# A change to a kernel

A Trainium2 kernel in raw Bass. Each change is traced through the code before it is run; then its result is given, and at the end why.

## The inputs

The reference program's inputs, by name, type and shape:

~~~text
L0_attn_x: float32 [8, 512, 128]
L0_attn_norm_w: float32 [128]
L0_attn_x_proj_w: float32 [136, 128]
L0_attn_dt_proj_w: float32 [128, 8]
L0_attn_dt_proj_b: float32 [128]
L0_attn_A_log: float32 [128, 64]
L0_attn_D: float32 [128]
L0_attn_out_proj_w: float32 [128, 128]
L0_ffn_w_gate: float32 [8, 128]
L0_ffn_W1: float32 [8, 128, 512]
L0_ffn_b1: float32 [8, 512]
L0_ffn_W2: float32 [8, 512, 128]
L0_ffn_b2: float32 [8, 128]
~~~

## The kernel

This version passes the check below. Parts that the changes do not touch are left out, as marked.

~~~python
# ... lines 1 to 3 stand in the diff
ALU = mybir.AluOpType
ACT = mybir.ActivationFunctionType
AXIS_X = mybir.AxisListType.X
F32 = mybir.dt.float32
BF16 = mybir.dt.bfloat16
P = 128
DIM = 128
STATE = 64
CHUNK = 64
TOK = 512
TILES = TOK // P
CHUNKS = TOK // CHUNK
DT_RANK = 8
EXPERTS = 8
HID = 512
KT = HID // P
C_GROUP = 32
C_GROUPS = STATE // C_GROUP
PARTS = 3
GROUP = 8
GROUPS = STATE // GROUP
QUARTER = 16
QUARTERS = STATE // QUARTER
BLOCK = 16
BLOCKS = TOK // BLOCK
PAIRS = P // BLOCK
PLANES = 4
GELU_RING = 4
# ... lines 32 to 38 stand in the diff
    eng.wait_ge(sem, count)
def sandwich_kernel(nc, x, norm_w, x_proj_wT, dt_proj_wT, dt_proj_b, A_log, D, out_proj_wT,
                    w_gateT, W1, b1, W2, b2, ident_in, earlier_in, out):
    B = x.shape[0]
    x_dram = x.rearrange("b (j p) d -> b p j d", p=P)
    out_dram = out.rearrange("b (j p) d -> b p j d", p=P)
    b_planes = [nc.dram_tensor(f"b_planes{i}", [PLANES, QUARTERS, BLOCK, BLOCKS * QUARTER], BF16, kind="Internal").ap()
                for i in range(2)]
    with ExitStack() as ctx:
        def sb(name, shape, dt=F32):
            return ctx.enter_context(nc.sbuf_tensor(name, shape, dt))
# ... lines 50 to 55 left out
        select = sb("select", [PARTS * C_GROUP, C_GROUP], BF16)
        earlier = sb("earlier", [P, EXPERTS, EXPERTS])
        minus_half = sb("minus_half", [P, TILES])
# ... lines 59 to 63 left out
        a_exp = sb("a_exp", [P, STATE])
        a_neg = sb("a_neg", [P, STATE])
        d_skip = sb("d_skip", [P, 1])
        w_out = sb("w_out", [P, DIM])
        w_gate = sb("w_gate", [P, EXPERTS])
        w_up = sb("w_up", [P, EXPERTS, HID])
        b_up = sb("b_up", [P, EXPERTS, KT])
# ... lines 71 to 87 stand in the diff
        rms = sb("rms", [P, TILES])
        rstd_rms = sb("rstd_rms", [P, TILES])
# ... lines 90 to 96 stand in the diff
        gate_e = sb("gate_e", [P, TILES, EXPERTS])
        gate_s = sb("gate_s", [P, TILES])
        gate_r = sb("gate_r", [P, TILES])
        gate_p = sb("gate_p", [P, TILES, EXPERTS])
        above = sb("above", [P, TILES, EXPERTS, EXPERTS])
        tied = sb("tied", [P, TILES, EXPERTS, EXPERTS])
        rank = sb("rank", [P, TILES, EXPERTS])
        combine = sb("combine", [P, TILES, EXPERTS])
        ffn_acc = sb("ffn_acc", [P, TILES, DIM])
        ffn_ln = attn_ln
        out_tile = sb("out_tile", [P, TILES, DIM])
        xnT = sb("xnT", [P, TOK])
        soft_pos = sb("soft_pos", [P, TOK])
        soft_abs = sb("soft_abs", [P, TOK])
        low = soft_abs[0:DT_RANK, :]
        xn_blocks = soft_pos
        combineT = soft_pos[0:EXPERTS, :]
        rest = sb("rest", [P, TOK])
        c_hi = sb("c_hi", [STATE, TOK], BF16)
        c_mid = sb("c_mid", [STATE, TOK], BF16)
        c_lo = sb("c_lo", [STATE, TOK], BF16)
        c_parts = [[sb(f"c_parts{i}_{g}", [PARTS * C_GROUP, TOK], BF16) for g in range(C_GROUPS)] for i in range(2)]
        b_part = [sb(f"b_part{s}", [P, QUARTERS, TILES, QUARTER], BF16) for s in range(PARTS)]
        u_part = [sb(f"u_part{s}", [P, TILES, DIM], BF16) for s in range(PARTS)]
        u_rows = sb("u_rows", [P, BLOCKS, DIM], BF16)
        b_spread = [sb(f"b_spread{i}", [P, BLOCK, BLOCKS, QUARTER], BF16) for i in range(2)]
        delta = [sb(f"delta{i}", [P, TOK]) for i in range(2)]
        delta_x = sb("delta_x", [P, TOK])
        decay = [sb(f"decay{i}", [P, CHUNKS * GROUP * CHUNK]) for i in range(2)]
        state = [sb(f"state{i}", [P, CHUNKS * GROUP * CHUNK]) for i in range(2)]
        term = [sb(f"term{i}", [P, TOK]) for i in range(4)]
        y_acc = [sb(f"y_acc{i}", [P, TOK]) for i in range(2)]
        z2T = sb("z2T", [P, TOK])
        hidden = [sb(f"hidden{i}", [P, TOK]) for i in range(GELU_RING)]
        drive = [bank(f"drive{i}") for i in range(2)]
        c_rows = [bank(f"c_rows{i}") for i in range(2)]
        h_bank = [bank(f"h_bank{i}") for i in range(2)]
        y_bank = bank("y_bank")
        misc = bank("misc")
        misc_tok = misc[:, :].rearrange("p (j d) -> p j d", j=TILES)
# ... lines 137 to 142 left out
        ffn_in = sem("ffn_in")
        decay_zeroed = sem("decay_zeroed")
# ... lines 145 to 150 left out
        in_stats = sem("in_stats")
        in_halves = sem("in_halves")
        in_moments = sem("in_moments")
        in_var = sem("in_var")
        in_rstd = sem("in_rstd")
        in_rstd2 = sem("in_rstd2")
        in_rstd2v = sem("in_rstd2v")
        in_rms_e = sem("in_rms_e")
        in_rms = sem("in_rms")
        in_scales = sem("in_scales")
        z_ready = sem("z_ready")
# ... lines 162 to 170 left out
        c_parts_in = sem("c_parts_in")
# ... lines 172 to 178 left out
        u_hi_ready = sem("u_hi_ready")
        u_rest_ready = sem("u_rest_ready")
        u_mid_ready = sem("u_mid_ready")
        u_lo_ready = sem("u_lo_ready")
        u_rows_in = sem("u_rows_in")
        spread_in = [sem(f"spread_in{i}") for i in range(2)]
# ... lines 185 to 191 left out
        delta_ready = sem("delta_ready")
        drive_input_ready = sem("drive_input_ready")
        drive_shown = sem("drive_shown")
        c_shown = sem("c_shown")
        decay_ready = sem("decay_ready")
        scanned = sem("scanned")
        term_ready = sem("term_ready")
        term_added = sem("term_added")
        attn_ready = sem("attn_ready")
        attn_stats = sem("attn_stats")
        attn_halves = sem("attn_halves")
        attn_moments = sem("attn_moments")
        attn_var = sem("attn_var")
        attn_rstd = sem("attn_rstd")
        attn_normed = sem("attn_normed")
        mid_sum = sem("mid_sum")
        mid_stats = sem("mid_stats")
        mid_halves = sem("mid_halves")
        mid_moments = sem("mid_moments")
        mid_var = sem("mid_var")
        mid_rstd = sem("mid_rstd")
        z2_ready = sem("z2_ready")
        z2_turned = sem("z2_turned")
        z2T_ready = sem("z2T_ready")
        gate_shown = sem("gate_shown")
        gate_max_ready = sem("gate_max_ready")
        gate_l_ready = sem("gate_l_ready")
        gate_e_ready = sem("gate_e_ready")
# ... lines 220 to 234 left out
        expert_added = sem("expert_added")
        ffn_stats = sem("ffn_stats")
        ffn_halves = sem("ffn_halves")
        ffn_moments = sem("ffn_moments")
        ffn_var = sem("ffn_var")
        ffn_rstd = sem("ffn_rstd")
        ffn_normed = sem("ffn_normed")
# ... lines 242 to 254 stand in the diff
        @block.sync
        def _(sp):
            sp.dma_start(x_in[0][:, :, :], x_dram[0]).then_inc(x_loaded[0], 16)
            sp.dma_start(ident[:, :], ident_in).then_inc(weights_in, 16)
            for s in range(PARTS):
                sp.dma_start(ident3[C_GROUP * s:C_GROUP * (s + 1), :], ident_in[0:C_GROUP, 0:C_GROUP]).then_inc(weights_in, 16)
# ... lines 261 to 270 left out
            def spread(g, par, k, only=range(BLOCK)):
                for t in only:
                    planes = b_planes[par][:, k, t, :].rearrange("(a s) x -> a s x", a=1).to_broadcast([2, PLANES, BLOCKS * QUARTER])
                    sp.dma_start(b_spread[k % 2][t:P:BLOCK, t, :, :].rearrange("s q n -> s (q n)"),
                                 planes).then_inc(spread_in[k % 2], 16)
# ... lines 276 to 295 left out
            spread(0, 0, 0)
            sp.wait_ge(u_lo_ready, 1)
            u_rows_of(0)
            spread(0, 0, 1)
            sp.dma_start(w_up[:, :, :], W1.rearrange("e p h -> p e h")).then_inc(ffn_in, 16)
            sp.dma_start(b_up[:, :, :], b1).then_inc(ffn_in, 16)
# ... lines 302 to 309 stand in the diff
                                 ).then_inc(x_loaded[1 - par], 16)
                if scan:
# ... lines 312 to 318 stand in the diff
                    sp.wait_ge(u_lo_ready, b + 2)
# ... lines 320 to 378 stand in the diff
            nc.scalar.activation(a_exp[:, :], a_log[:, :], ACT.Exp).then_inc(a_exp_done, 1)
            act.wait_ge(a_exp_done, 1)
            nc.scalar.mul(a_neg[:, :], a_exp[:, :], -1.0).then_inc(a_ready, 1)
            def prep(g, par, at):
# ... lines 383 to 417 left out
                if at == 7:
                    act.wait_ge(soft_split, g + 1)
                    nc.scalar.activation(soft_abs[:, :], misc[:, :], ACT.Abs, bias=b_dt[:, :]).then_inc(abs_ready, 1)
                    act.wait_ge(abs_ready, g + 1)
                    nc.scalar.activation(soft_abs[:, :], soft_abs[:, :], ACT.Exp, scale=-1.0).then_inc(soft_exp_ready, 1)
                    act.wait_ge(soft_exp_ready, g + 1)
# ... lines 424 to 430 stand in the diff
                    act.wait_ge(h_shown, unit + 1)
                    if e > 0:
# ... lines 433 to 490 stand in the diff
            pe.wait_ge(select_built, 1)
            def block_tokens(tile, j):
                return tile[:, j * P:(j + 1) * P]
            def prep(g, at, after_post):
                if at == 0:
                    pe.wait_ge(z_ready, g + 1)
# ... lines 497 to 500 left out
                    for j in range(TILES):
                        last = nc.tensor.transpose(misc[:, j * P:(j + 1) * P], zn_tok[:, j, :], ident[:, :])
# ... lines 503 to 526 left out
                if at == 6:
# ... lines 528 to 530 left out
                    for j in range(TILES):
                        last = nc.tensor.transpose(misc[:, j * P:(j + 1) * P], block_tokens(delta_x, j), ident[:, :])
# ... lines 533 to 564 stand in the diff
                        pe.wait_ge(hidden_ready, unit - 1)
                    nc.tensor.matmul(h_bank[k % 2][:, :], w_up[:, e, k * P:(k + 1) * P], z2T[:, :],
                                     start=True, stop=True).then_inc(h_shown, 1)
                def down(e, k):
                    unit = f * EXPERTS * KT + e * KT + k
                    pe.wait_ge(hidden_ready, unit + 1)
                    if k == 0 and e > 0:
                        pe.wait_ge(expert_added, f * EXPERTS + e)
                    for j in range(TILES):
                        last = nc.tensor.matmul(y_tok[:, j, :], hidden[k % GELU_RING][:, j * P:(j + 1) * P],
# ... lines 575 to 641 stand in the diff
                last = nc.vector.memset(decay[i][:, :], 0.0)
            last.then_inc(decay_zeroed, 1)
            for i in range(2):
# ... lines 645 to 681 stand in the diff
                    nc.vector.tensor_tensor(rest[0:STATE, :], misc[0:STATE, :], c_hi[:, :], ALU.subtract).then_inc(c_rest_ready, 1)
                if at == 3:
                    dve.wait_ge(c_mid_ready, g + 1)
                    nc.vector.tensor_tensor(c_lo[:, :], rest[0:STATE, :], c_mid[:, :], ALU.subtract).then_inc(c_lo_ready, 1)
# ... lines 686 to 711 left out
                if at == 9:
                    dve.wait_ge(u_mid_ready, g + 1)
                    nc.vector.tensor_tensor(u_part[2][:, :, :], rest_tok, u_part[1][:, :, :],
                                            ALU.subtract).then_inc(u_lo_ready, 1)
            prep(0, 0, 0, 0)
            dve.wait_ge(weights_in, 16 * WEIGHTS)
            nc.vector.tensor_copy(select[:, :], ident3[:, :]).then_inc(select_built, 1)
# ... lines 719 to 770 stand in the diff
                        nc.vector.reciprocal(gate_r[:, :], gate_s[:, :]).then_inc(gate_r_ready, 1)
                        dve.wait_ge(gate_r_ready, f + 1)
                        nc.vector.tensor_tensor(gate_p[:, :, :], gate_e[:, :, :],
                                                gate_r[:, :].rearrange("p (j a) -> p j a", a=1)
                                                .to_broadcast([P, TILES, EXPERTS]), ALU.mult).then_inc(gate_p_ready, 1)
                        dve.wait_ge(gate_p_ready, f + 1)
                        for j in range(TILES):
# ... lines 778 to 780 left out
                            last = nc.vector.tensor_tensor(tied[:, j, :, :], other, this, ALU.is_equal)
# ... lines 782 to 797 left out
                def add_expert(e):
                    dve.wait_ge(y_added, f * EXPERTS * KT + (e + 1) * KT)
                    dve.wait_ge(ffn_acc_set, f + 1)
                    if e > 0:
                        dve.wait_ge(expert_added, f * EXPERTS + e)
                    for j in range(TILES):
                        last = nc.vector.scalar_tensor_tensor(out=ffn_acc[:, j, :], in0=y_tok[:, j, :],
# ... lines 805 to 840 stand in the diff
    import numpy as np
    import concourse.bacc as bacc
    from concourse.bass_utils import run_bass_kernel_spmd
# ... lines 844 to 863 left out
~~~

## The check

Each version is built for the chip and then run in the instruction-level simulator with its race detector on. The run must end, and the outputs must be finite and agree with the reference within bounds. A version can fail by a data race, a semaphore race, a deadlock, NaN or inf, wrong values, a read of memory that it has not written, or a refusal by the build. The simulator fills memory that was never written with NaN and refuses most reads of bytes that still belong to an earlier tile.

## Change 1, to the kernel above

~~~diff
--- before.py
+++ after.py
@@ -1,3 +1,4 @@
+from collections import namedtuple
 from contextlib import ExitStack
 import concourse.bass as bass
 from concourse import mybir
@@ -32,7 +33,12 @@
 LN_EPS = 1e-5
 RMS_EPS = 1e-6
 STEPS = STATE + GROUP
-EXPERT_AT = [GROUP * (e + 1) + 1 for e in range(EXPERTS)]
+FIRST = GROUP
+EXPERT_AT = [4, 12, 21, 29, 37, 46, 54, 62]
+UP_AT = (0, 1, 3, 4)
+DOWN_AT = (5, 6, 7, 8)
+ADD_AT = 8
+Moments = namedtuple("Moments", "stats mean_sum mean_gap squares mean gap_part within var var_eps rstd")
 def wait_for(eng, sem, count):
     if isinstance(count, int) and count <= 0:
         return
@@ -71,17 +77,12 @@
         w_down = sb("w_down", [P, EXPERTS, KT, DIM])
         b_down = sb("b_down", [EXPERTS, DIM])
         x_in = [sb(f"x_in{i}", [P, TILES, DIM]) for i in range(2)]
-        stats = sb("stats", [P, TILES, 6])
-        mean_sum = sb("mean_sum", [P, TILES])
-        mean_gap = sb("mean_gap", [P, TILES])
-        squares = sb("squares", [P, TILES])
-        mean = sb("mean", [P, TILES])
-        gap_part = sb("gap_part", [P, TILES])
-        within = sb("within", [P, TILES])
-        var = sb("var", [P, TILES])
         rms_eps = sb("rms_eps", [P, TILES])
-        var_eps = sb("var_eps", [P, TILES])
-        rstd = sb("rstd", [P, TILES])
+        def moments(name):
+            return Moments(*[sb(f"{name}_{part}", [P, TILES, 6] if part == "stats" else [P, TILES])
+                             for part in Moments._fields])
+        row_moments = moments("row")
+        ffn_moments_of = moments("ffn")
         rms_t = sb("rms_t", [P, TILES])
         rms_v = sb("rms_v", [P, TILES])
         rms_e = sb("rms_e", [P, TILES])
@@ -90,7 +91,7 @@
         z_tok = sb("z_tok", [P, TILES, DIM])
         zn_tok = sb("zn_tok", [P, TILES, DIM])
         attn_ln = sb("attn_ln", [P, TILES, DIM])
-        x_mid = sb("x_mid", [P, TILES, DIM])
+        x_mid = [sb(f"x_mid{i}", [P, TILES, DIM]) for i in range(2)]
         z2_tok = zn_tok
         gate_max = sb("gate_max", [P, TILES])
         gate_l = sb("gate_l", [P, TILES, EXPERTS])
@@ -242,13 +243,14 @@
         out_ready = sem("out_ready")
         out_stored = sem("out_stored")
         block = ctx.enter_context(nc.Block())
-        def beats(eng, beat):
-            beat(0, 0, 0, post=False)
+        def beats(eng, start, beat):
+            start(0, 0)
+            beat(0, 0, 0, ffn=False)
             with eng.Fori(1, B // 2) as i:
                 beat(2 * i - 1, i - 1, 1)
                 beat(2 * i, i, 0)
-            beat(B - 1, B // 2 - 1, 1, prep=False)
-            beat(B, B // 2, 0, scan=False, prep=False)
+            beat(B - 1, B // 2 - 1, 1, more=False)
+            beat(B, B // 2, 0, scan=False, more=False)
         WEIGHTS = 13
         U_LOADS = 7
         SPREAD_LOADS = BLOCK
@@ -302,8 +304,10 @@
             for e in range(EXPERTS):
                 sp.dma_start(w_down[:, e, :, :], W2[e].rearrange("(k p) d -> p k d", p=P)).then_inc(ffn_in, 16)
             sp.dma_start(b_down[:, :], b2).then_inc(ffn_in, 16)
-            def beat(b, half, par, post=True, scan=True, prep=True):
-                if post and prep:
+            def start(b, par):
+                pass
+            def beat(b, half, par, ffn=True, scan=True, more=True):
+                if ffn and more:
                     nxt = b + 1 if isinstance(b, int) else sp.snap(b + 1)
                     sp.wait_ge(mid_sum, b)
                     sp.dma_start(x_in[1 - par][:, :, :], x_dram[bass.ds(nxt, 1)].rearrange("a p j d -> (a p) j d")
@@ -312,7 +316,7 @@
                     for k in range(2, QUARTERS):
                         sp.wait_ge(drive_shown, b * STATE + (k - 1) * QUARTER)
                         spread(b, par, k)
-                if prep:
+                if more:
                     c_parts_of(b + 1, 1 - par)
                     b_planes_of(b + 1, 1 - par)
                     sp.wait_ge(b_stored, 16 * PLANES * QUARTERS * (b + 2))
@@ -320,59 +324,58 @@
                     spread(b + 1, 1 - par, 0)
                     sp.wait_ge(drive_shown, (b + 1) * STATE)
                     u_rows_of(b + 1)
-                    spread(b + 1, 1 - par, 1, range(BLOCK - 1))
-                if post:
+                    spread(b + 1, 1 - par, 1, range(BLOCK if isinstance(b, int) and b == 0 else BLOCK - 1))
+                if ffn:
                     done = b - 1 if isinstance(b, int) else sp.snap(b - 1)
                     sp.wait_ge(out_ready, b)
                     sp.dma_start(out_dram[bass.ds(done, 1)].rearrange("a p j d -> (a p) j d"), out_tile[:, :, :]
                                  ).then_inc(out_stored, 16)
                     sp.wait_ge(out_stored, 16 * b)
-                if prep:
+                if more and ffn:
                     spread(b + 1, 1 - par, 1, range(BLOCK - 1, BLOCK))
-            beats(sp, beat)
+            beats(sp, start, beat)
         FFN_LOADS = 3 + EXPERTS
+        PREP_AT = (5, 9, 25, 28, 34, 37, 43, 47, 52, 55)
         @block.gpsimd
         def _(pool):
             nc.gpsimd.memset(rms_eps[:, :], RMS_EPS)
             nc.gpsimd.memset(minus_half[:, :], -0.5).then_inc(half_set, 1)
             pool.wait_ge(half_set, 1)
+            def power(m, var_sem, rstd_sem, count):
+                pool.wait_ge(var_sem, count)
+                nc.gpsimd.tensor_tensor(m.rstd[:, :], m.var_eps[:, :], minus_half[:, :], ALU.pow).then_inc(rstd_sem, 1)
             def prep_rstd(g):
-                pool.wait_ge(in_var, g + 1)
-                nc.gpsimd.tensor_tensor(rstd[:, :], var_eps[:, :], minus_half[:, :], ALU.pow).then_inc(in_rstd, 1)
+                m = row_moments
+                power(m, in_var, in_rstd, g + 1)
                 pool.wait_ge(in_rstd, g + 1)
-                nc.gpsimd.tensor_tensor(rms_t[:, :], rstd[:, :], rstd[:, :], ALU.mult).then_inc(in_rstd2, 1)
+                nc.gpsimd.tensor_tensor(rms_t[:, :], m.rstd[:, :], m.rstd[:, :], ALU.mult).then_inc(in_rstd2, 1)
                 pool.wait_ge(in_rstd2, g + 1)
-                nc.gpsimd.tensor_tensor(rms_v[:, :], rms_t[:, :], var[:, :], ALU.mult).then_inc(in_rstd2v, 1)
+                nc.gpsimd.tensor_tensor(rms_v[:, :], rms_t[:, :], m.var[:, :], ALU.mult).then_inc(in_rstd2v, 1)
                 pool.wait_ge(in_rstd2v, g + 1)
                 nc.gpsimd.tensor_tensor(rms_e[:, :], rms_v[:, :], rms_eps[:, :], ALU.add).then_inc(in_rms_e, 1)
                 pool.wait_ge(in_rms_e, g + 1)
                 nc.gpsimd.tensor_tensor(rms[:, :], rms_e[:, :], minus_half[:, :], ALU.pow).then_inc(in_rms, 1)
                 pool.wait_ge(in_rms, g + 1)
-                nc.gpsimd.tensor_tensor(rstd_rms[:, :], rms[:, :], rstd[:, :], ALU.mult).then_inc(in_scales, 1)
+                nc.gpsimd.tensor_tensor(rstd_rms[:, :], rms[:, :], m.rstd[:, :], ALU.mult).then_inc(in_scales, 1)
             prep_rstd(0)
-            def beat(b, half, par, post=True, scan=True, prep=True):
-                f = b - 1
+            def start(b, par):
+                pass
+            def beat(b, half, par, ffn=True, scan=True, more=True):
                 if scan:
                     pool.wait_ge(skip_ready, b + 1)
-                if post:
-                    pool.wait_ge(attn_var, f + 1)
-                    nc.gpsimd.tensor_tensor(rstd[:, :], var_eps[:, :], minus_half[:, :], ALU.pow).then_inc(attn_rstd, 1)
-                    pool.wait_ge(mid_var, f + 1)
-                    nc.gpsimd.tensor_tensor(rstd[:, :], var_eps[:, :], minus_half[:, :], ALU.pow).then_inc(mid_rstd, 1)
-                for n in range(STATE if scan else 0):
-                    if scan:
+                    for n in range(STATE):
                         done = b * STATE + n
                         pool.wait_ge(term_ready, done + 1)
                         wait_for(pool, term_added, done)
                         nc.gpsimd.tensor_tensor(y_acc[par][:, :], y_acc[par][:, :], term[n % 4][:, :],
                                                 ALU.add).then_inc(term_added, 1)
-                    if prep and n == 3:
-                        prep_rstd(b + 1)
-                if post:
-                    pool.wait_ge(ffn_var, f + 1)
-                    nc.gpsimd.tensor_tensor(rstd[:, :], var_eps[:, :], minus_half[:, :],
-                                            ALU.pow).then_inc(ffn_rstd, 1)
-            beats(pool, beat)
+                        if more and n == PREP_AT[0] + 1:
+                            prep_rstd(b + 1)
+                    power(row_moments, attn_var, attn_rstd, b + 1)
+                    power(row_moments, mid_var, mid_rstd, b + 1)
+                if ffn:
+                    power(ffn_moments_of, ffn_var, ffn_rstd, b)
+            beats(pool, start, beat)
         @block.scalar
         def _(act):
             act.wait_ge(weights_in, 16 * WEIGHTS)
@@ -424,7 +427,20 @@
                     nc.scalar.activation(soft_abs[:, :], soft_abs[:, :], ACT.Ln, bias=1.0).then_inc(soft_ready, 1)
             for at in range(10):
                 prep(0, 0, at)
-            def beat(b, half, par, post=True, scan=True, prep_=True):
+            def decays(r, par, g, first, last):
+                for n in range(GROUP * g + first, GROUP * g + last):
+                    out = decay[g % 2][:, :].rearrange("p (c n t) -> p c n t", n=GROUP, t=CHUNK)
+                    nc.scalar.activation(out[:, :, n % GROUP, 1:CHUNK],
+                                         delta[par][:, :].rearrange("p (c t) -> p c t", t=CHUNK)[:, :, 1:CHUNK],
+                                         ACT.Exp, scale=a_neg[:, n:n + 1]).then_inc(decay_ready, 1)
+            def start(b, par):
+                act.wait_ge(delta_ready, b + 1)
+                act.wait_ge(decay_zeroed, 1)
+                decays(b, par, 0, 0, GROUP)
+                decays(b, par, 1, 0, GROUP)
+            prep_at = (16, 19, 24, 27, 33, 35, 41, 44, 50, 53)
+            decays_at = (0, 8, 16, 24, 32, 40, 49, 57)
+            def beat(b, half, par, ffn=True, scan=True, more=True):
                 f = b - 1
                 def gelu(e, k):
                     unit = f * EXPERTS * KT + e * KT + k
@@ -433,58 +449,43 @@
                         act.wait_ge(y_added, unit + 1 - GELU_RING)
                     nc.scalar.activation(hidden[k % GELU_RING][:, :], h_bank[k % 2][:, :], ACT.Gelu,
                                          bias=b_up[:, e, k:k + 1]).then_inc(hidden_ready, 1)
-                if scan:
-                    act.wait_ge(delta_ready, b + 1)
-                if post:
+                if ffn:
                     act.wait_ge(ffn_in, 16 * FFN_LOADS)
-                def decays(g, first, last):
-                    for n in range(GROUP * g + first, GROUP * g + last):
-                        out = decay[g % 2][:, :].rearrange("p (c n t) -> p c n t", n=GROUP, t=CHUNK)
-                        nc.scalar.activation(out[:, :, n % GROUP, 1:CHUNK],
-                                             delta[par][:, :].rearrange("p (c t) -> p c t", t=CHUNK)[:, :, 1:CHUNK],
-                                             ACT.Exp, scale=a_neg[:, n:n + 1]).then_inc(decay_ready, 1)
-                behind = {3: (1,), 4: (3,), 5: (5,), 6: (7,), 7: (9,)}
-                at_end = {2: (0,), 3: (2,), 4: (4,), 5: (6,), 6: (8,)}
-                if scan:
-                    if not (isinstance(b, int) and b == 0):
-                        act.wait_ge(scanned, b * STATE - GROUP)
-                    else:
-                        act.wait_ge(decay_zeroed, 1)
-                    decays(0, 0, GROUP)
-                for period in range(GROUPS + 1):
-                    more = scan and period + 1 < GROUPS
-                    if more:
-                        if period > 0:
-                            act.wait_ge(scanned, b * STATE + period * GROUP)
-                        elif not (isinstance(b, int) and b == 0):
-                            act.wait_ge(scanned, b * STATE)
-                        if post and period == 1:
-                            act.wait_ge(gate_l_ready, f + 1)
-                            nc.scalar.activation(gate_e[:, :, :], gate_l[:, :, :], ACT.Exp).then_inc(gate_e_ready, 1)
-                        decays(period + 1, 0, 3)
-                    elif post and period == 1:
+                for pos in range(STEPS):
+                    for j, at in enumerate(decays_at):
+                        first = 2 * (pos - at)
+                        if first not in range(0, GROUP, 2):
+                            continue
+                        if j + 2 < GROUPS and scan:
+                            g = j + 2
+                            if first == 0:
+                                act.wait_ge(scanned, b * STATE + GROUP * (g - 1))
+                            decays(b, par, g, first, first + 2)
+                        elif j + 2 >= GROUPS and more:
+                            g = j + 2 - GROUPS
+                            if first == 0 and g == 0:
+                                act.wait_ge(delta_ready, b + 2)
+                            if first == 0:
+                                act.wait_ge(scanned, (b + 1) * STATE + GROUP * (g - 1))
+                            decays(b + 1, 1 - par, g, first, first + 2)
+                    if ffn and pos == 1:
+                        act.wait_ge(z2_turned, f + 1)
+                        nc.scalar.copy(z2T[:, :], misc[:, :]).then_inc(z2T_ready, 1)
+                    if ffn and pos == 3:
                         act.wait_ge(gate_l_ready, f + 1)
                         nc.scalar.activation(gate_e[:, :, :], gate_l[:, :, :], ACT.Exp).then_inc(gate_e_ready, 1)
-                    if post and period > 0:
+                    if more and pos in prep_at:
+                        prep(b + 1, 1 - par, prep_at.index(pos))
+                    if ffn and pos in EXPERT_AT:
                         for k in range(KT):
-                            gelu(period - 1, k)
-                    if prep_:
-                        for at in behind.get(period, ()):
-                            prep(b + 1, 1 - par, at)
-                    if more:
-                        decays(period + 1, 3, GROUP)
-                    if prep_:
-                        for at in at_end.get(period, ()):
-                            prep(b + 1, 1 - par, at)
-                    if post and period == 0:
-                        act.wait_ge(z2_turned, f + 1)
-                        nc.scalar.copy(z2T[:, :], misc[:, :]).then_inc(z2T_ready, 1)
-                    if post and period == 1:
+                            gelu(EXPERT_AT.index(pos), k)
+                    if ffn and pos == 8:
                         act.wait_ge(combine_turned, f + 1)
                         nc.scalar.copy(combineT, misc[0:EXPERTS, :]).then_inc(combineT_ready, 1)
+                    if ffn and pos == 10:
                         act.wait_ge(bias_shown, f + 1)
                         nc.scalar.copy(ffn_acc[:, :, :], misc_tok).then_inc(ffn_acc_set, 1)
-            beats(act, lambda b, half, par, post=True, scan=True, prep=True: beat(b, half, par, post, scan, prep))
+            beats(act, start, beat)
         @block.tensor
         def _(pe):
             pe.wait_ge(weights_in, 16 * WEIGHTS)
@@ -533,32 +534,38 @@
                     last.then_inc(u_turned, 1)
             for at in range(7):
                 prep(0, at, False)
-            def beat(b, half, par, post=True, scan=True, prep_=True):
+            def show_drive(r, step):
+                g, w = step // GROUP, step % CHUNKS
+                k, first = GROUP * g // QUARTER, GROUP * g % QUARTER
+                if w == 0 and first == 0:
+                    pe.wait_ge(spread_in[k % 2], 16 * SPREAD_LOADS * (2 * r + k // 2 + 1))
+                wait_for(pe, scanned, r * STATE + step - 1)
+                bank_view = drive[step % 2][:, :].rearrange("p (n j t) -> p j n t", n=GROUP, j=TILES)
+                for j in range(TILES):
+                    q = TILES * w + j
+                    last = nc.tensor.matmul(bank_view[:, j, :, :], u_rows[:, q, :],
+                                            b_spread[k % 2][:, :, q, first:first + GROUP].rearrange("p t n -> p n t"),
+                                            start=True, stop=True)
+                last.then_inc(drive_shown, 1)
+            def show_c(r, par, n):
+                wait_for(pe, term_ready, r * STATE + n - 1)
+                nc.tensor.matmul(c_rows[n % 2][:, :],
+                                 select[:, n % C_GROUP:n % C_GROUP + 1].to_broadcast([PARTS * C_GROUP, P]),
+                                 c_parts[par][n // C_GROUP][:, :], start=True, stop=True).then_inc(c_shown, 1)
+            def states(r, par, step):
+                if step == 0:
+                    pe.wait_ge(c_parts_in, 16 * PARTS * C_GROUPS * (r + 1))
+                    pe.wait_ge(u_rows_in, 16 * U_LOADS * (r + 1))
+                if step < STATE:
+                    show_drive(r, step)
+                if step >= GROUP:
+                    show_c(r, par, step - GROUP)
+            def start(b, par):
+                for step in range(FIRST):
+                    states(b, par, step)
+            prep_at = (14, 16, 22, 30, 38, 41, 48)
+            def beat(b, half, par, ffn=True, scan=True, more=True):
                 f = b - 1
-                def show_drive(step):
-                    g, w = step // GROUP, step % CHUNKS
-                    k, first = GROUP * g // QUARTER, GROUP * g % QUARTER
-                    if w == 0 and first == 0:
-                        pe.wait_ge(spread_in[k % 2], 16 * SPREAD_LOADS * (2 * b + k // 2 + 1))
-                    wait_for(pe, scanned, b * STATE + step - 1)
-                    bank_view = drive[step % 2][:, :].rearrange("p (n j t) -> p j n t", n=GROUP, j=TILES)
-                    for j in range(TILES):
-                        q = TILES * w + j
-                        last = nc.tensor.matmul(bank_view[:, j, :, :], u_rows[:, q, :],
-                                                b_spread[k % 2][:, :, q, first:first + GROUP].rearrange("p t n -> p n t"),
-                                                start=True, stop=True)
-                    last.then_inc(drive_shown, 1)
-                def show_c(n):
-                    wait_for(pe, term_ready, b * STATE + n - 1)
-                    nc.tensor.matmul(c_rows[n % 2][:, :],
-                                     select[:, n % C_GROUP:n % C_GROUP + 1].to_broadcast([PARTS * C_GROUP, P]),
-                                     c_parts[par][n // C_GROUP][:, :], start=True, stop=True).then_inc(c_shown, 1)
-                def states(step):
-                    if scan:
-                        if step < STATE:
-                            show_drive(step)
-                        if step >= GROUP:
-                            show_c(step - GROUP)
                 def up(e, k):
                     unit = f * EXPERTS * KT + e * KT + k
                     if e > 0 or k >= 2:
@@ -575,67 +582,54 @@
                                                 w_down[:, e, k, :], start=(k == 0 and j == 0), stop=(k == KT - 1),
                                                 skip_group_check=True)
                     last.then_inc(y_added, 1)
-                if scan:
-                    pe.wait_ge(c_parts_in, 16 * PARTS * C_GROUPS * (b + 1))
-                    pe.wait_ge(u_rows_in, 16 * U_LOADS * (b + 1))
-                prep_at = (22, 24, 30, 38, 46, 48, 55)
-                n = 0
-                while n < STEPS:
-                    if post and n == 1:
-                        pe.wait_ge(term_added, b * STATE)
-                        pe.wait_ge(u_hi_ready, b + (1 if scan else 0))
-                        pe.wait_ge(u_rest_ready, b + (1 if scan else 0))
-                        for j in range(TILES):
-                            last = nc.tensor.matmul(misc_tok[:, j, :], y_acc[1 - par][:, j * P:(j + 1) * P],
-                                                    w_out[:, :], start=True, stop=True)
-                        last.then_inc(attn_ready, 1)
-                    if post and n == 7:
+                for pos in range(STEPS):
+                    if ffn and pos == 1:
                         pe.wait_ge(z2_ready, f + 1)
                         pe.wait_ge(attn_normed, f + 1)
                         for j in range(TILES):
                             last = nc.tensor.transpose(misc[:, j * P:(j + 1) * P], z2_tok[:, j, :], ident[:, :])
                         last.then_inc(z2_turned, 1)
-                    if post and n == 8:
+                    if ffn and pos == 3:
                         pe.wait_ge(z2T_ready, f + 1)
                         for j in range(TILES):
                             last = nc.tensor.matmul(misc_gate[:, j, :], z2T[:, j * P:(j + 1) * P], w_gate[:, :],
                                                     start=True, stop=True)
                         last.then_inc(gate_shown, 1)
-                    if post and n == 15:
+                    if ffn and pos == 8:
                         pe.wait_ge(combine_ready, f + 1)
                         pe.wait_ge(gate_l_ready, f + 1)
                         for j in range(TILES):
                             last = nc.tensor.transpose(misc[0:EXPERTS, j * P:(j + 1) * P], combine[:, j, :], ident[:, :])
                         last.then_inc(combine_turned, 1)
+                    if ffn and pos == 11:
                         pe.wait_ge(combineT_ready, f + 1)
                         for j in range(TILES):
                             last = nc.tensor.matmul(misc_tok[:, j, :], combineT[:, j * P:(j + 1) * P], b_down[:, :],
                                                     start=True, stop=True)
                         last.then_inc(bias_shown, 1)
-                    if prep_ and n in prep_at:
-                        prep(b + 1, prep_at.index(n), post)
-                    if post and n in EXPERT_AT:
-                        e = EXPERT_AT.index(n)
-                        if e == 0:
-                            pe.wait_ge(ffn_in, 16 * FFN_LOADS)
-                        up(e, 0)
-                        up(e, 1)
-                        states(n)
-                        up(e, 2)
-                        states(n + 1)
-                        up(e, 3)
-                        states(n + 2)
-                        down(e, 0)
-                        down(e, 1)
-                        states(n + 3)
-                        down(e, 2)
-                        states(n + 4)
-                        down(e, 3)
-                        n += 5
-                        continue
-                    states(n)
-                    n += 1
-            beats(pe, lambda b, half, par, post=True, scan=True, prep=True: beat(b, half, par, post, scan, prep))
+                    if scan and pos == 67:
+                        pe.wait_ge(term_added, (b + 1) * STATE)
+                        pe.wait_ge(u_hi_ready, b + (2 if more else 1))
+                        pe.wait_ge(u_rest_ready, b + (2 if more else 1))
+                        for j in range(TILES):
+                            last = nc.tensor.matmul(misc_tok[:, j, :], y_acc[par][:, j * P:(j + 1) * P],
+                                                    w_out[:, :], start=True, stop=True)
+                        last.then_inc(attn_ready, 1)
+                    if more and pos in prep_at:
+                        prep(b + 1, prep_at.index(pos), ffn)
+                    if ffn:
+                        for e, at in enumerate(EXPERT_AT):
+                            if pos - at in DOWN_AT:
+                                down(e, DOWN_AT.index(pos - at))
+                            if pos == at == EXPERT_AT[0]:
+                                pe.wait_ge(ffn_in, 16 * FFN_LOADS)
+                            if pos - at in UP_AT:
+                                up(e, UP_AT.index(pos - at))
+                    if scan and pos + FIRST < STEPS:
+                        states(b, par, pos + FIRST)
+                    if more and pos + FIRST >= STEPS:
+                        states(b + 1, 1 - par, pos + FIRST - STEPS)
+            beats(pe, start, beat)
         @block.vector
         def _(dve):
             for i in range(2):
@@ -645,37 +639,37 @@
                 last = nc.vector.memset(b_spread[i][:, :, :, :].rearrange("p t q n -> p (t q n)").bitcast(F32), 0.0)
             last = nc.vector.memset(u_rows[96:P, :, :].rearrange("p q d -> p (q d)").bitcast(F32), 0.0)
             last.then_inc(spread_zeroed, 1)
-            def token_stats(src, stats_sem, halves_sem, moments_sem, var_sem, count):
+            def token_stats(m, src, stats_sem, halves_sem, moments_sem, var_sem, count):
                 for j in range(TILES):
-                    last = nc.vector.bn_stats(stats[:, j, :], src[:, j, :])
+                    last = nc.vector.bn_stats(m.stats[:, j, :], src[:, j, :])
                 last.then_inc(stats_sem, 1)
                 dve.wait_ge(stats_sem, count)
-                nc.vector.tensor_tensor(mean_sum[:, :], stats[:, :, 1], stats[:, :, 4], ALU.add)
-                nc.vector.tensor_tensor(mean_gap[:, :], stats[:, :, 1], stats[:, :, 4], ALU.subtract)
-                nc.vector.tensor_tensor(squares[:, :], stats[:, :, 2], stats[:, :, 5], ALU.add).then_inc(halves_sem, 1)
+                nc.vector.tensor_tensor(m.mean_sum[:, :], m.stats[:, :, 1], m.stats[:, :, 4], ALU.add)
+                nc.vector.tensor_tensor(m.mean_gap[:, :], m.stats[:, :, 1], m.stats[:, :, 4], ALU.subtract)
+                nc.vector.tensor_tensor(m.squares[:, :], m.stats[:, :, 2], m.stats[:, :, 5], ALU.add).then_inc(halves_sem, 1)
                 dve.wait_ge(halves_sem, count)
-                nc.vector.tensor_scalar(mean[:, :], mean_sum[:, :], 0.5, None, ALU.mult)
-                nc.vector.scalar_tensor_tensor(out=gap_part[:, :], in0=mean_gap[:, :], scalar=0.25, in1=mean_gap[:, :],
+                nc.vector.tensor_scalar(m.mean[:, :], m.mean_sum[:, :], 0.5, None, ALU.mult)
+                nc.vector.scalar_tensor_tensor(out=m.gap_part[:, :], in0=m.mean_gap[:, :], scalar=0.25, in1=m.mean_gap[:, :],
                                                op0=ALU.mult, op1=ALU.mult)
-                nc.vector.tensor_scalar(within[:, :], squares[:, :], 1.0 / DIM, None, ALU.mult).then_inc(moments_sem, 1)
+                nc.vector.tensor_scalar(m.within[:, :], m.squares[:, :], 1.0 / DIM, None, ALU.mult).then_inc(moments_sem, 1)
                 dve.wait_ge(moments_sem, count)
-                nc.vector.tensor_tensor(var[:, :], within[:, :], gap_part[:, :], ALU.add)
-                nc.vector.scalar_tensor_tensor(out=var_eps[:, :], in0=within[:, :], scalar=LN_EPS, in1=gap_part[:, :],
+                nc.vector.tensor_tensor(m.var[:, :], m.within[:, :], m.gap_part[:, :], ALU.add)
+                nc.vector.scalar_tensor_tensor(out=m.var_eps[:, :], in0=m.within[:, :], scalar=LN_EPS, in1=m.gap_part[:, :],
                                                op0=ALU.add, op1=ALU.add).then_inc(var_sem, 1)
-            def normalise(dst, src, scale):
+            def normalise(m, dst, src, scale):
                 for j in range(TILES):
-                    last = nc.vector.tensor_scalar(dst[:, j, :], src[:, j, :], mean[:, j:j + 1], scale[:, j:j + 1],
+                    last = nc.vector.tensor_scalar(dst[:, j, :], src[:, j, :], m.mean[:, j:j + 1], scale[:, j:j + 1],
                                                    ALU.subtract, ALU.mult)
                 return last
             def prep(g, half_g, par, at):
                 if at == 0:
                     dve.wait_ge(x_loaded[par], 16 * (half_g + 1))
-                    token_stats(x_in[par], in_stats, in_halves, in_moments, in_var, g + 1)
+                    token_stats(row_moments, x_in[par], in_stats, in_halves, in_moments, in_var, g + 1)
                 if at == 1:
                     dve.wait_ge(in_scales, g + 1)
                     wait_for(dve, z_turned, g)
-                    normalise(z_tok, x_in[par], rstd)
-                    normalise(zn_tok, x_in[par], rstd_rms).then_inc(z_ready, 1)
+                    normalise(row_moments, z_tok, x_in[par], row_moments.rstd)
+                    normalise(row_moments, zn_tok, x_in[par], rstd_rms).then_inc(z_ready, 1)
                 if at == 2:
                     dve.wait_ge(c_hi_ready, g + 1)
                     wait_for(dve, u_lo_ready, g)
@@ -719,52 +713,57 @@
             for at in range(1, 10):
                 prep(0, 0, 0, at)
             dve.wait_ge(a_ready, 1)
-            def beat(b, half, par, post=True, scan=True, prep_=True):
+            def state_of(r, step):
+                g, w = step // GROUP, step % CHUNKS
+                if w == 0:
+                    dve.wait_ge(decay_ready, r * STATE + GROUP * (g + 1))
+                    wait_for(dve, term_ready, r * STATE + GROUP * (g - 1))
+                dve.wait_ge(drive_shown, r * STATE + step + 1)
+                part = bass.ts(w, GROUP * CHUNK)
+                nc.vector.tensor_tensor_scan(state[g % 2][:, part], decay[g % 2][:, part], drive[step % 2][:, :],
+                                             0.0, ALU.mult, ALU.add).then_inc(scanned, 1)
+            def term_of(r, n):
+                done = r * STATE + n
+                g = n // GROUP
+                dve.wait_ge(c_shown, done + 1)
+                if n % GROUP == 0:
+                    dve.wait_ge(scanned, r * STATE + GROUP * (g + 1))
+                wait_for(dve, term_added, done - 3)
+                states = state[g % 2][:, :].rearrange("p (c n t) -> p c n t", n=GROUP, t=CHUNK)
+                nc.vector.tensor_tensor(term[n % 4][:, :].rearrange("p (c t) -> p c t", t=CHUNK),
+                                        states[:, :, n % GROUP, :],
+                                        c_rows[n % 2][:, :].rearrange("p (c t) -> p c t", t=CHUNK),
+                                        ALU.mult).then_inc(term_ready, 1)
+            def start(b, par):
+                for step in range(FIRST):
+                    state_of(b, step)
+            def beat(b, half, par, ffn=True, scan=True, more=True):
                 f = b - 1
-                def state_of(step):
-                    g, w = step // GROUP, step % CHUNKS
-                    if w == 0:
-                        dve.wait_ge(decay_ready, b * STATE + GROUP * (g + 1))
-                        wait_for(dve, term_ready, b * STATE + GROUP * (g - 1))
-                    dve.wait_ge(drive_shown, b * STATE + step + 1)
-                    part = bass.ts(w, GROUP * CHUNK)
-                    nc.vector.tensor_tensor_scan(state[g % 2][:, part], decay[g % 2][:, part], drive[step % 2][:, :],
-                                                 0.0, ALU.mult, ALU.add).then_inc(scanned, 1)
-                def term_of(n):
-                    done = b * STATE + n
-                    g = n // GROUP
-                    dve.wait_ge(c_shown, done + 1)
-                    if n % GROUP == 0:
-                        dve.wait_ge(scanned, b * STATE + GROUP * (g + 1))
-                    wait_for(dve, term_added, done - 3)
-                    states = state[g % 2][:, :].rearrange("p (c n t) -> p c n t", n=GROUP, t=CHUNK)
-                    nc.vector.tensor_tensor(term[n % 4][:, :].rearrange("p (c t) -> p c t", t=CHUNK),
-                                            states[:, :, n % GROUP, :],
-                                            c_rows[n % 2][:, :].rearrange("p (c t) -> p c t", t=CHUNK),
-                                            ALU.mult).then_inc(term_ready, 1)
-                def post_step(at):
+                def close(at):
+                    m = row_moments
                     if at == 0:
-                        dve.wait_ge(attn_ready, f + 1)
-                        token_stats(misc_tok, attn_stats, attn_halves, attn_moments, attn_var, f + 1)
+                        dve.wait_ge(attn_ready, b + 1)
+                        token_stats(m, misc_tok, attn_stats, attn_halves, attn_moments, attn_var, b + 1)
                     if at == 1:
-                        dve.wait_ge(attn_rstd, f + 1)
-                        normalise(attn_ln, misc_tok, rstd).then_inc(attn_normed, 1)
-                        dve.wait_ge(attn_normed, f + 1)
-                        nc.vector.tensor_tensor(x_mid[:, :, :], attn_ln[:, :, :], x_in[1 - par][:, :, :],
+                        dve.wait_ge(attn_rstd, b + 1)
+                        normalise(m, attn_ln, misc_tok, m.rstd).then_inc(attn_normed, 1)
+                        dve.wait_ge(attn_normed, b + 1)
+                        nc.vector.tensor_tensor(x_mid[par][:, :, :], attn_ln[:, :, :], x_in[par][:, :, :],
                                                 ALU.add).then_inc(mid_sum, 1)
-                        dve.wait_ge(mid_sum, f + 1)
-                        token_stats(x_mid, mid_stats, mid_halves, mid_moments, mid_var, f + 1)
+                        dve.wait_ge(mid_sum, b + 1)
+                        token_stats(m, x_mid[par], mid_stats, mid_halves, mid_moments, mid_var, b + 1)
                     if at == 2:
-                        dve.wait_ge(mid_rstd, f + 1)
-                        normalise(z2_tok, x_mid, rstd).then_inc(z2_ready, 1)
-                    if at == 3:
+                        dve.wait_ge(mid_rstd, b + 1)
+                        normalise(m, z2_tok, x_mid[par], m.rstd).then_inc(z2_ready, 1)
+                def gate(at):
+                    if at == 0:
                         dve.wait_ge(gate_shown, f + 1)
                         nc.vector.tensor_reduce(gate_max[:, :], misc_gate, AXIS_X, ALU.max).then_inc(gate_max_ready, 1)
                         dve.wait_ge(gate_max_ready, f + 1)
                         nc.vector.tensor_tensor(gate_l[:, :, :], misc_gate,
                                                 gate_max[:, :].rearrange("p (j a) -> p j a", a=1)
                                                 .to_broadcast([P, TILES, EXPERTS]), ALU.subtract).then_inc(gate_l_ready, 1)
-                    if at == 4:
+                    if at == 1:
                         dve.wait_ge(gate_e_ready, f + 1)
                         nc.vector.tensor_reduce(gate_s[:, :], gate_e[:, :, :], AXIS_X, ALU.add).then_inc(gate_s_ready, 1)
                         dve.wait_ge(gate_s_ready, f + 1)
@@ -805,36 +804,41 @@
                                                               scalar=combine[:, j, e:e + 1], in1=ffn_acc[:, j, :],
                                                               op0=ALU.mult, op1=ALU.add)
                     last.then_inc(expert_added, 1)
-                def finish():
-                    dve.wait_ge(expert_added, (f + 1) * EXPERTS)
-                    token_stats(ffn_acc, ffn_stats, ffn_halves, ffn_moments, ffn_var, f + 1)
-                    dve.wait_ge(ffn_rstd, f + 1)
-                    normalise(ffn_ln, ffn_acc, rstd).then_inc(ffn_normed, 1)
-                    dve.wait_ge(ffn_normed, f + 1)
-                    if not prep_:
-                        dve.wait_ge(out_stored, 16 * f)
-                    nc.vector.tensor_tensor(out_tile[:, :, :], ffn_ln[:, :, :], x_mid[:, :, :],
-                                            ALU.add).then_inc(out_ready, 1)
-                post_at = (2, 4, 6, 8, 10)
-                prep_at = (11, 16, 33, 36, 41, 45, 50, 54, 57, 60)
-                for step in range(STEPS):
-                    if scan and step >= GROUP and step % GROUP == 0:
-                        term_of(step - GROUP)
-                    if scan and step < STATE:
-                        state_of(step)
-                    if scan and step >= GROUP and step % GROUP > 0:
-                        term_of(step - GROUP)
-                    if post and step in post_at:
-                        post_step(post_at.index(step))
-                    if prep_ and step in prep_at:
-                        prep(b + 1, half + par, 1 - par, prep_at.index(step))
-                    if post and step > 2 * GROUP and step % GROUP == 1:
-                        add_expert(step // GROUP - 2)
-                if post:
-                    add_expert(EXPERTS - 1)
-                if post:
-                    finish()
-            beats(dve, lambda b, half, par, post=True, scan=True, prep=True: beat(b, half, par, post, scan, prep))
+                def finish(at):
+                    m = ffn_moments_of
+                    if at == 0:
+                        dve.wait_ge(expert_added, (f + 1) * EXPERTS)
+                        token_stats(m, ffn_acc, ffn_stats, ffn_halves, ffn_moments, ffn_var, f + 1)
+                    if at == 1:
+                        dve.wait_ge(ffn_rstd, f + 1)
+                        normalise(m, ffn_ln, ffn_acc, m.rstd).then_inc(ffn_normed, 1)
+                        dve.wait_ge(ffn_normed, f + 1)
+                        if not more:
+                            dve.wait_ge(out_stored, 16 * f)
+                        nc.vector.tensor_tensor(out_tile[:, :, :], ffn_ln[:, :, :], x_mid[1 - par][:, :, :],
+                                                ALU.add).then_inc(out_ready, 1)
+                for pos in range(STEPS):
+                    step = pos + FIRST
+                    if scan and step < STEPS:
+                        if step % GROUP == 0:
+                            term_of(b, step - GROUP)
+                        if step < STATE:
+                            state_of(b, step)
+                        if step % GROUP > 0:
+                            term_of(b, step - GROUP)
+                    if more and step >= STEPS:
+                        state_of(b + 1, step - STEPS)
+                    if scan and pos in (67, 69, 71):
+                        close((67, 69, 71).index(pos))
+                    if ffn and pos in (2, 4):
+                        gate((2, 4).index(pos))
+                    if more and pos in PREP_AT:
+                        prep(b + 1, half + par, 1 - par, PREP_AT.index(pos))
+                    if ffn and pos - ADD_AT in EXPERT_AT:
+                        add_expert(EXPERT_AT.index(pos - ADD_AT))
+                    if ffn and pos in (70, 71):
+                        finish((70, 71).index(pos))
+            beats(dve, start, beat)
 _INS = ['L0_attn_x', 'L0_attn_norm_w', 'x_proj_wT', 'dt_proj_wT', 'L0_attn_dt_proj_b', 'L0_attn_A_log', 'L0_attn_D',
         'out_proj_wT', 'w_gateT', 'L0_ffn_W1', 'b1_cols', 'L0_ffn_W2', 'L0_ffn_b2', 'ident', 'earlier']
 def kernel(**inputs):
~~~

### Trace

1. Hunks in diff order, without judgement.
- Constants: `FIRST = 8`, new `EXPERT_AT`, `UP_AT`, `DOWN_AT`, `ADD_AT`, `Moments`.
- Buffers: the single moment tiles become `row_moments` and `ffn_moments_of`; `x_mid` becomes two buffers.
- `beats` gains `start`; its flags are renamed `ffn`, `scan`, `more`.
- SP: the last `spread` piece for k=1 is split off only when `ffn`.
- Pool: `prep_rstd` moves after term 6; attn, mid and ffn powers close the beat.
- ACT: decays run two groups ahead, crossing into row b+1; gelu and prep go by `pos`.
- PE: states run 8 steps ahead; the out-projection moves to pos 67 of its own beat; `up` and `down` are spread over positions.
- DVE: states run ahead; `close` at 67/69/71, `gate` at 2/4, `finish` at 70/71.

2. Space: the additions are one `x_mid` (4*128*4 = 2048 bytes per partition) and one set of moments (96 + 9*16 = 240 bytes). Growth is small and the full total cannot be formed, as several tiles are left out. No finding.

3. Does `x_mid` or `x_in` get overwritten early? `close(1)` in beat b writes `x_mid[par]`; `finish(1)` in the same beat reads `x_mid[1 - par]`, row b-1. SP loads `x_in[1 - par]` after `sp.wait_ge(mid_sum, b)`, the closing of row b-1, which was the last reader of that buffer. Both close.

4. Moments: `prep` writes `row_moments` at pos 5 and uses it at pos 9 after `in_scales`, Pool's last increment there. `close` rewrites it from pos 67. `finish(0)` at pos 70 uses the other set, so the mid `rstd` that `close(2)` reads at pos 71 survives. Pool's order attn, mid, ffn matches DVE's 67, 69, 70. Closed by `m = ffn_moments_of`.

5. Decays. ACT j=0 at pos 0 makes g=2 in `decay[0]` after `scanned >= b*64+8`, so group 0 is scanned. j=6 at pos 49 makes group 0 of row b+1, after `delta_ready >= b+2` and `scanned >= (b+1)*64-8`, which covers group 6, the last user of that buffer. j=7 at pos 57 waits `(b+1)*64`; DVE reaches step 63 at pos 55. DVE needs g=2 at pos 8 and g=3 at pos 16. Counts hold: `start` makes groups 0 and 1 for row 0, and each later row gets 8 groups.

6. Spread: `b_spread[0]` is refilled for row b+1 after `u_lo_ready >= b+2`. DVE raises that at pos 55, after `state_of(b, 63)` waited for `drive_shown`. All readers of k=2 have finished. The split gives 16 pieces in both forms (16, or 15+1). Closed.

7. Misc bank around the row boundary. The out-projection at pos 67 waits `term_added` and the u reads. In beat B-1 no prep intervenes, so the earlier reader is the ACT copy raising `ffn_acc_set`. `add_expert(0)` waits for it, and PE's `down(1, 0)` waits `expert_added`, so order holds. The transpose at pos 1 waits `attn_normed`. Closed.

8. Gate chain, in a beat with ffn. PE pos 1 transposes; ACT pos 1 copies to `z2T`; PE pos 3 raises `gate_shown`; DVE pos 2 raises `gate_l_ready`; ACT pos 3 makes `gate_e`; DVE pos 4 makes `combine`; PE pos 8 turns it. In the meantime ACT pos 4 runs all four `gelu(0, k)`, and the last needs `up(0, 3)` at PE pos 4+4 = 8. PE pos 8 first waits for `combine_ready`, whose ACT input was issued at ACT pos 3, before that block. No cycle here.

9. The same question for expert 1: what stands on PE before `up(1, 3)`? `EXPERT_AT[1] = 12`, `UP_AT = (0, 1, 3, 4)`, so its four ups sit at PE positions 12, 13, 15 and 16. ACT at pos 12 executes `for k in range(KT): gelu(EXPERT_AT.index(pos), k)` whole; `gelu(1, 3)` stops on `act.wait_ge(h_shown, unit + 1)` until PE's pos 16 work.

10. PE at pos 16 first reaches `if more and pos in prep_at: prep(b + 1, prep_at.index(pos), ffn)`; `prep_at = (14, 16, ...)`, so this is prep stage 1. Only after it comes the `if ffn` block with `up(1, 3)`. Stage 0 at PE pos 14 transposed `zn_tok` into all of `misc` (4 times 128 fp32 columns, a full 2 KiB bank as the Trainium skill's PSUM page sizes it).

11. Who consumes that stage 0 result? GpSimd and DMA cannot touch PSUM, as the same page states. DVE's printed stages 0 and 1 (pos 5 and 9) do not read `misc`, and its stage 2 is at pos 25, waiting on `c_hi_ready`. That leaves ACT stage 0, in `prep_at = (16, 19, ...)`, at ACT pos 16. ACT is in program order, so it gets there only after `gelu(1, 3)`.

12. Does PE stage 1 wait for ACT stage 0? Its body is left out. The printed bank allocations are `drive` 2, `c_rows` 2, `h_bank` 2, `y_bank`, `misc`: all eight. During ffn the others hold live scan or expert data, so stage 1 has `misc` as its natural target. That use needs ACT's copy first. The old schedule agrees: PE stages at 22 and 24 straddled ACT's `at_end = {2: (0,)}`, after `gelu(1)` and before `gelu(2)`, with expert 1's four ups done at n 17 to 19.

13. The cycle: PE pos 16 waits for ACT stage 0; ACT waits at pos 12 for `h_shown` of (1, 3); that matmul stands behind PE's wait. PE's documented reorder concerns weight loads, and MATMULs keep program order, so `up(1, 3)` does not pass. It takes `ffn` and `more` together: beat 1, the first trip of `Fori(1, B // 2)`. Beat 0 has no ffn and escapes. The inputs give `L0_attn_x` as float32 [8, 512, 128] and the kernel has `B = x.shape[0]`, so B is 8 and the loop over pairs is not empty.

14. Remaining stages. Expert 4 at pos 37 has `up(4, 3)` at 41, and PE stage 5 is also at 41 with ACT stage 6 at 41: the same shape, met later. PE 22 needs ACT 19, before gelu at 21; PE 30 needs ACT 24, before 29; PE 38 needs ACT 33, before 37; PE 48 needs ACT 44, before 46. Those close, so the hazard is confined to positions where prep shares the k=3 slot.

15. Weighing: buffers, counts and moments hold. The finding is the circular wait among PE stage 1, ACT stage 0 and `gelu(1, 3)` in beat 1, met on every schedule since all three are program order. If stage 1 lacked the wait, the overwrite of `misc` would race instead, which is less likely. The forecast is that the kernel hangs in its first beat with both ffn and prep. The remaining doubt is the unseen body of PE stage 1.

Verdict before the run: it deadlocks (chance of passing: 13 in 100).

### Result

The version was refused by the build.

~~~text
AssertionError: ran out of SBUF while allocating tensor hidden3 (dt.float32[128, 512]); need 2048B, have 704B (base=228640, top=229344)
  line 865, in kernel: sandwich_kernel(nc, *args, out)
  line 131, in sandwich_kernel: hidden = [sb(f"hidden{i}", [P, TOK]) for i in range(GELU_RING)]
  line 55, in sb: return ctx.enter_context(nc.sbuf_tensor(name, shape, dt))
~~~

## Trying a fix

Allocation stops at `hidden3`: it needs 2048 bytes per partition and 704 remain, a shortage of 1344. The change set this off with the second `x_mid`, 4*128*4 = 2048 bytes, and the second moment set; step 2 made no finding. A repair must free 1344 bytes yet keep row b-1's `x_mid` through the next beat. `finish(1)` is the last reader of `x_mid[1 - par]`, so its sum can be written there, and `out_tile`, 2048 bytes, can go. Nothing on the chip writes that buffer again before `close(1)` of the next beat.

Steps 9 to 14 name a second, likely fault: PE prep stages at 16 and 41 precede `up(1, 3)` and `up(4, 3)`, which ACT's `gelu` needs before its own prep stages. The ups must come first.

~~~diff
--- before.py
+++ after.py
@@ -106,5 +106,4 @@
         ffn_acc = sb("ffn_acc", [P, TILES, DIM])
         ffn_ln = attn_ln
-        out_tile = sb("out_tile", [P, TILES, DIM])
         xnT = sb("xnT", [P, TOK])
         soft_pos = sb("soft_pos", [P, TOK])
@@ -329,5 +328,5 @@
                     done = b - 1 if isinstance(b, int) else sp.snap(b - 1)
                     sp.wait_ge(out_ready, b)
-                    sp.dma_start(out_dram[bass.ds(done, 1)].rearrange("a p j d -> (a p) j d"), out_tile[:, :, :]
+                    sp.dma_start(out_dram[bass.ds(done, 1)].rearrange("a p j d -> (a p) j d"), x_mid[1 - par][:, :, :]
                                  ).then_inc(out_stored, 16)
                     sp.wait_ge(out_stored, 16 * b)
@@ -616,6 +615,4 @@
                                                     w_out[:, :], start=True, stop=True)
                         last.then_inc(attn_ready, 1)
-                    if more and pos in prep_at:
-                        prep(b + 1, prep_at.index(pos), ffn)
                     if ffn:
                         for e, at in enumerate(EXPERT_AT):
@@ -626,4 +623,6 @@
                             if pos - at in UP_AT:
                                 up(e, UP_AT.index(pos - at))
+                    if more and pos in prep_at:
+                        prep(b + 1, prep_at.index(pos), ffn)
                     if scan and pos + FIRST < STEPS:
                         states(b, par, pos + FIRST)
@@ -816,5 +815,5 @@
                         if not more:
                             dve.wait_ge(out_stored, 16 * f)
-                        nc.vector.tensor_tensor(out_tile[:, :, :], ffn_ln[:, :, :], x_mid[1 - par][:, :, :],
+                        nc.vector.tensor_tensor(x_mid[1 - par][:, :, :], ffn_ln[:, :, :], x_mid[1 - par][:, :, :],
                                                 ALU.add).then_inc(out_ready, 1)
                 for pos in range(STEPS):
~~~

Dropping `out_tile` leaves 2752 bytes before `hidden3`, so it fits with 704 to spare. The store of row b-1 finishes before SP issues the held-back spread piece, which PE and then DVE await at pos 8 of the next beat, well before `close(1)` writes the buffer at 69. With the ups ahead of prep, both circular waits open. Left-out prep bodies may still hold another wait or race; that is the main doubt. Chance of passing: 77 in 100.

The patched version passed the check.

The run confirms that the patched version builds and passes; it was not run on a chip. Writing the sum into `x_mid[1 - par]` cures the overflow and keeps both row buffers. It gives up the separate output buffer, so `close(1)` now depends on the store through the held-back spread piece. The later `prep` call rests on a guess at left-out lines, and no run tested it alone. Different `prep_at` positions could mend the same order.

## Why change 1 failed

The rule is one of capacity: every `sb(...)` stays allocated until the `ExitStack` closes, so buffers whose uses never meet in time still add up. The skill's SBUF page bounds the sum at about 208 KiB per partition. Before the change one `x_mid` and one set of moments served every phase. The second set is 96 + 9*16 = 240 bytes, so the additions come to 2288 and the old kernel had about 944 to spare (likely; padding is not shown).

On a chip. The build refuses this version, so no program exists and nothing reaches a chip.

The trace in hindsight. Step 2 went wrong: "Growth is small and the full total cannot be formed". It counted 2048 + 240 correctly and set that against no limit. The printed tiles of the failing version, `hidden` included, add to 211684 bytes. The SBUF page of the Trainium skill gives about 208 KiB usable, so only about 1,100 remain. The left-out tiles must hold at least `ident` for 128-row float32 transposes (512), the source of `a_exp` (256) and the projection weights (likely DT_RANK + 2*STATE = 136 and DIM = 128 float32 columns, 1056 bytes); these 1824 bytes do not fit. The widths of the projection weights are inferred, so the sum would have shown the refusal as likely. Step 15 repeats the error in "buffers, counts and moments hold".

The cycle of steps 9 to 13 was neither confirmed nor refuted: the build stopped before it, and the patched version calls PE's `prep` after the ups of the same position, at 16 and at 41. The forecast of a hang named a different failure from the one that the build reported.

To carry over. When a change doubles a buffer or adds a set of tiles in a kernel that already fills SBUF, sum every printed tile against the usable bytes per partition, and bound the unprinted ones by how they are used, before calling the growth small.
